# A change to a kernel

A Trainium2 kernel in raw Bass. Each change is traced through the code before it is run; then its result is given, and at the end why.

## The inputs

From the reference program:

~~~python
kernel_name = 'mk_adaln_ffn_d2_seqx_r8_b57a33'
~~~

The reference program's inputs, by name, type and shape:

~~~text
x: float32 [128, 32, 512]
cond_128: float32 [128, 128]
fside_S_0: float32 [32]
L0_cond_weight: float32 [32, 8, 9]
L0_cond_c_weight: float32 [32, 128]
L0_ffn_W_gate: float32 [512, 8]
L0_ffn_b_gate: float32 [8]
L0_ffn_W_e: float32 [8, 512, 512]
L0_ffn_b_e: float32 [8, 512]
L1_cond_W0: float32 [128, 128]
L1_cond_b0: float32 [128]
L1_cond_W1: float32 [128, 128]
L1_cond_b1: float32 [128]
L1_cond_W2: float32 [128, 8]
L1_cond_b2: float32 [8]
L1_cond_weight: float32 [8, 32, 32, 1]
L1_cond_bias_k: float32 [8, 32]
L1_ffn_qweight: int32 [64, 512]
L1_ffn_scales: float32 [512, 1]
L1_ffn_zeros: float32 [512, 1]
L1_ffn_bias: float32 [512]
~~~

## The kernel

This version passes the check below. Parts that the changes do not touch are left out, as marked.

~~~python
from contextlib import ExitStack
import numpy as np
import concourse.bass as bass
from concourse import mybir
F32 = mybir.dt.float32
BF16 = mybir.dt.bfloat16
F32R = mybir.dt.float32r
I32 = mybir.dt.int32
U32 = mybir.dt.uint32
ALU = mybir.AluOpType
ACT = mybir.ActivationFunctionType
AX = mybir.AxisListType
P = 128
N, C, L = 128, 32, 512
SUB = P // C
NG = N // SUB
TAPS, PAD, CG = 9, 4, 8
PH = L // P
B = 32
MH = P // B
SHIFTS = 3
KW = TAPS + 2 * (PH - 1)
E = 8
REGION = P + N * C
NT = (2 * N * C - E) // P + E
SURE = 2 * N * C // P
U = 4
XR = 4
FR = 8
DEPTH = 3
DR = 8
LK = L + 2
NO_PAIR = 1 << 20
EARLY = 8
AHEAD = 4
PRIMED = 4
BLOCKS = N * C // P
RS = B + 2
RK = 2 * B + 6
def live(i, n):
    return not isinstance(i, int) or 0 <= i < n
def wait(eng, sem, value):
    if not isinstance(value, int) or value > 0:
        eng.wait_ge(sem, value)
def stepped(eng, step, first, lo, hi, last):
    assert (hi - lo) % U == 0 and lo % U == 0
    for i in range(first, lo):
        step(i, i % U)
    with eng.Fori(0, (hi - lo) // U) as k:
        base = k * U + lo
        for j in range(U):
            step(base + j, j)
    for i in range(hi, last):
        step(i, i % U)
def unrolled(step, first, last):
    for i in range(first, last):
        step(i, i % U)
def ring_count(i, j, ring):
    return (i - j % ring) * (16 // ring) + 16
def build_program(nc, x, cond, fside, conv_w, ctx_w, w_gate, b_gate, w_e, b_e,
                  w0, b0, w1, b1, w2, b2, mix_w, mix_b, qweight, scales, zeros, bias, out):
    ctx = ExitStack()
    with ctx:
        def sb(name, shape, dt=F32):
            return ctx.enter_context(nc.sbuf_tensor(name, shape, dt))
        def sem(name):
            return ctx.enter_context(nc.semaphore(name))
        def dram(name, shape):
            return nc.dram_tensor(name, shape, F32, kind="Internal").ap()
# ... lines 70 to 80 left out
        token_rows = rows_r[0:RK, :]
        mix_bd = sb("mix_bd", [P, NG, P])
        wq = sb("wq", [P, 4, L], F32R)
        scale_bc = sb("scale_bc", [P, L])
        zero_bc = sb("zero_bc", [P, L])
        bias_bc = sb("bias_bc", [P, L])
        xt = sb("xt", [P, XR, L])
        x_quad = [xt[i * C:(i + 1) * C, :, :] for i in range(XR)]
        ring_a = sb("ring_a", [P, 2, L])
        phases = sb("phases", [P, 2, SUB, P + 2])
        lT = sb("lT", [P, AHEAD, L])
        hT = lT[:, 2:4, :]
        token_list = sb("token_list", [P, U, LK])
        htok = token_list[:, :, 0:L]
        ring_b = sb("ring_b", [P, U, L])
        orow_list = sb("orow_list", [P, 2, LK])
        orow = orow_list[:, :, 0:L]
        ident = sb("ident", [P, P])
        before = sb("before", [P, P], BF16)
        ones = sb("ones", [P, P], BF16)
        wconv = sb("wconv", [P, SHIFTS, PH, C])
        wg = sb("wg", [P, PH, E + P])
        bg_bc = sb("bg_bc", [P, E])
        iota_e = sb("iota_e", [P, E])
        region = sb("region", [P, E])
# ... lines 106 to 199 left out
        bank = [ctx.enter_context(nc.psum_tensor(f"bank{i}", [P, 512], F32)) for i in range(4)]
        ps_both = ctx.enter_context(nc.psum_tensor("bank45", [P, 2, 512], F32))
        bank += [ps_both[:, 0, :], ps_both[:, 1, :]]
        bank += [ctx.enter_context(nc.psum_tensor(f"bank{i}", [P, 512], F32)) for i in (6, 7)]
# ... lines 204 to 209 left out
        pads_ready = sem("pads_ready")
        consts = sem("consts")
        mixbd_zero = sem("mixbd_zero")
# ... lines 213 to 219 left out
        gate_ident = sem("gate_ident")
# ... lines 221 to 225 left out
        we_in = sem("we_in")
        x_in = [sem(f"x_in{i}") for i in range(XR)]
        dve_taps = sem("dve_taps")
        act_taps = sem("act_taps")
        wT_done = sem("wT_done")
        wconv_ready = sem("wconv_ready")
        condT_done = sem("condT_done")
        condT_ready = sem("condT_ready")
        ctx_mm = sem("ctx_mm")
        gate_sum = sem("gate_sum")
        ctx_ready = sem("ctx_ready")
        gbias_ready = sem("gbias_ready")
        deq = sem("deq")
        act_split = sem("act_split")
        dve_split = sem("dve_split")
        conv_done = sem("conv_done")
        hT_ready = sem("hT_ready")
        tok_done = sem("tok_done")
        tok_ready = sem("tok_ready")
        logit_ready = sem("logit_ready")
        top_ready = sem("top_ready")
        topi_ready = sem("topi_ready")
        expert_ready = sem("expert_ready")
        chosen1_ready = sem("chosen1_ready")
        chosen_ready = sem("chosen_ready")
# ... lines 251 to 267 left out
        lT_ready = sem("lT_ready")
# ... lines 269 to 292 left out
        N_CONSTS = 16
        WARM_START = 8
        N_RANK = 10
        N_NIBBLES = N_RANK + 3 + 2 + 4 * 2
        N_DEQ = N_NIBBLES + 3 + 3 + 3
        zeros_t = orow_list[:, 0, :]
        lo1, hi1 = U, NG // 2
        mlp_first = NG - 2 * U
        snap = hi1
        counted = snap - 1
        N_EARLY = 19
        lo2, hi2 = 2 * U, NT // U * U - 2 * U
        block = ctx.enter_context(nc.Block())
        def filled_by(g):
            return EARLY + E * (g + 2)
        def y_of(g):
            return htok[:, g, :] if g < PRIMED else y_t[:, g % U, :]
        def pick_taps(copy, phases_of, taps_ready):
            for t in range(SHIFTS):
                for p in phases_of:
                    k0 = PH * t - p + PH - 1
                    ins = copy(wsel[:, t * PH + p, :, :], wfull[:, :, k0:k0 + PH].rearrange("o i q -> o q i"))
                ins.then_inc(taps_ready, 1)
        def split_phase(copy, q, jq, jb):
            return copy(phases[q * C:(q + 1) * C, jb, :, 1:P + 1],
                        x_quad[jq].rearrange("c s (l q) -> c q s l", q=PH)[:, q, :, :])
        @block.sync
        def _(sp):
            sp.dma_start(x_quad[0], x_sub[0]).then_inc(x_in[0], 16)
            sp.wait_ge(wfull_zero, 1)
            for s in range(2):
                rows = slice(s * CG, (s + 1) * CG)
                sp.dma_start(wfull[rows, rows, PH - 1:PH - 1 + TAPS], conv_w[rows]).then_inc(convw_in, 16)
            sp.dma_start(cond_sb[:, :], cond).then_inc(cond_in, 16)
            sp.dma_start(cw_sb[:, :], ctx_w).then_inc(cond_in, 16)
            for g in range(1, XR):
                sp.dma_start(x_quad[g], x_sub[g]).then_inc(x_in[g], 16)
            for s in range(SUB):
                sp.dma_start(fs_col[s * C:(s + 1) * C, :], fside.rearrange("(c a) -> c a", a=1)).then_inc(fs_in, 16)
            def load_we(e):
                return sp.dma_start(we[:, bass.ds(e, 1), :, :].rearrange("m a p n -> m (a p n)"),
                                    w_e[bass.ds(e, 1)].rearrange("a (m p) n -> m (a p n)", p=PH)).then_inc(we_in, 16)
            def zero_head(e):
                return sp.dma_start(lists_d[bass.ds(e * REGION, P), :], zeros_t).then_inc(head_out, 16)
            sp.wait_ge(consts, N_CONSTS)
            load_we(0)
            zero_head(0)
            with sp.Fori(0, NG // XR - 1) as k:
                for j in range(XR):
                    sp.wait_ge(act_split, k * XR + j + 1)
                    sp.wait_ge(dve_split, k * XR + j + 1)
                    sp.dma_start(x_quad[j], x_sub[bass.ds(k * XR + XR + j, 1)].rearrange("a c s l -> c (a s) l")).then_inc(x_in[j], 16)
                load_we(k + 1)
                zero_head(k + 1)
            sp.wait_ge(early, N_EARLY)
            for j, s in enumerate(scattered):
                sp.wait_ge(s, 32 * len(range(j, counted, U)))
            row_reg = sp.alloc_register("row_reg")
            def list_step(s, j):
                a = s + U
                if live(a, NT):
                    ja = j
                    if isinstance(a, int) and a == EARLY:
                        sp.wait_ge(head_out, 16 * E)
                        for i, scat in enumerate(scattered):
                            sp.wait_ge(scat, 32 * len(range(i, NG, U)))
                        sp.wait_ge(tab_ready, 2)
                    if isinstance(a, int) and a < EARLY:
                        sp.reg_load(row_reg, tab_early[0:1, 0, a:a + 1])
                    else:
                        sp.reg_load(row_reg, tab[0:1, bass.ds(a - EARLY, 1)])
                    row = sp.snap(row_reg, min_val=0, max_val=E * REGION - P)
                    if isinstance(a, int) and a < XR:
                        sp.wait_ge(act_split, NG)
                        sp.wait_ge(dve_split, NG)
                    else:
                        wait(sp, lT_ready, a - XR + 1)
                        wait(sp, pair_ready, a - XR + 1)
                    for mh in range(MH):
                        sp.dma_start(xt[mh * B:(mh + 1) * B, ja, :].rearrange("r (h n) -> r h n", h=MH),
                                     lists_d[bass.ds(row, P), mh * P:(mh + 1) * P].rearrange("(h r) n -> r h n", r=B)
                                     ).then_inc(list_in[ja], 16)
                    sp.dma_start(keys[:, ja, :], lists_d[bass.ds(row, P), L:LK]).then_inc(list_in[ja], 16)
            for s in range(-U, 20):
                list_step(s, s % U)
                if s >= 16:
                    g = s - 16
                    sp.dma_start(htok[:, g, :], x_g[g]).then_inc(x3_in[g % XR], 16)
            stepped(sp, list_step, 20, 20, hi2 - U, NT - U)
            def load_x(a):
                sp.dma_start(xt[:, a % XR, :], x_g[a]).then_inc(x3_in[a % XR], 16)
            def load_pairs(a):
                sp.dma_start(found[:, a % FR, :, :], pairs_g[a]).then_inc(pairs_in[a % FR], 16)
            sp.wait_ge(lT_ready, NT)
            load_x(PRIMED)
            sp.wait_ge(exp_done, NT)
            for g in range(PRIMED, PRIMED + DEPTH):
                for i, done in enumerate(result_out):
                    sp.wait_ge(done, 16 * len(range(i, min(filled_by(g), NT), U)))
                load_pairs(g)
                if g + 1 < PRIMED + DEPTH:
                    load_x(g + 1)
            def row_step(g, j):
                sp.wait_ge(out_ready, g + 1)
                sp.dma_start(out_g[g], orow[:, j % 2, :]).then_inc(out_out[j % 2], 16)
                a = g + PRIMED + DEPTH
                if a < NG:
                    wait(sp, ya_ready, a - XR + 1)
                    load_x(a)
                    wait(sp, y_ready, a - FR + 1)
                    load_pairs(a)
# ... lines 404 to 407 left out
        def _(pool):
# ... lines 409 to 413 left out
            for edge in (0, P + 1):
                pool.memset(phases[:, :, :, edge:edge + 1], 0.0).then_inc(pads_ready, 1)
            for p in range(PH):
                pool.tensor_copy(wg[:, p, E:], ident[:, :]).then_inc(gate_ident, 1)
            pool.memset(before[:, :], 1.0).then_inc(consts, 1)
            pool.wait_ge(consts, 1)
            pool.dma_start(wg[:, :, 0:E], w_gate.rearrange("(m p) e -> m p e", p=PH)).then_inc(gate_in, 16)
            pool.affine_select(out=before[:, :], in_=before[:, :], compare_op=ALU.is_ge, fill=0.0, base=-1,
                               pattern=[[1, P]], channel_multiplier=-1).then_inc(consts, 1)
            pool.memset(ones[:, :], 1.0).then_inc(consts, 1)
            exact = dict(allow_small_or_imprecise_dtypes=True)
            pool.iota(iota_e[:, :], pattern=[[1, E]], base=0, channel_multiplier=0, **exact).then_inc(consts, 1)
            pool.iota(region[:, :], pattern=[[REGION, E]], base=P, channel_multiplier=0, **exact).then_inc(consts, 1)
            pool.iota(base[:, :], pattern=[[REGION, E]], base=P, channel_multiplier=0, **exact).then_inc(consts, 1)
            pool.iota(lane[:, :], pattern=[[0, 1]], base=0, channel_multiplier=1, **exact).then_inc(consts, 1)
            pool.iota(lane_i[:, :], pattern=[[0, 1]], base=0, channel_multiplier=1).then_inc(consts, 1)
            pool.memset(zero_row[:, :], 0.0).then_inc(consts, 1)
            pool.memset(prefix[:, :, :], 0.0).then_inc(consts, 1)
            pool.iota(slot_e[:, :, :], pattern=[[1, EARLY], [0, E]], base=0, channel_multiplier=0, **exact).then_inc(consts, 1)
            pool.memset(one_row[:, :], 1.0).then_inc(consts, 1)
            pool.iota(block_i, pattern=[[1, BLOCKS], [0, E]], base=1, channel_multiplier=0, **exact).then_inc(consts, 1)
            pool.memset(orow_list[:, 0, 0:L], 0.0).then_inc(consts, 1)
            pool.memset(orow_list[:, 0, L:LK], float(NO_PAIR)).then_inc(consts, 1)
            pool.iota(expert_of[:, :, 0:1], pattern=[[2 * P, NG], [0, 1]], base=0, channel_multiplier=2, **exact).then_inc(consts, 1)
            for dst, src in ((w0_sb[:, :], w0), (w1_sb[:, :], w1), (w2_sb[:, :], w2),
                             (b0_sb[:, :], b0.rearrange("(n a) -> n a", a=1)),
                             (b1_sb[:, :], b1.rearrange("(n a) -> n a", a=1)),
                             (b2_bc[:, :], b2.rearrange("(a e) -> a e", a=1).to_broadcast((P, E))),
                             (mixw_sb, mix_w.rearrange("k o i a -> k (o i a)")),
                             (mixb_w[:, :], mix_b)):
                pool.dma_start(dst, src).then_inc(mlp_in, 16)
            pool.memset(mix_bd[:, :, :], 0.0).then_inc(mixbd_zero, 1)
            def scatter_step(g, j):
                wait(pool, tok_ready, g + 1)
                wait(pool, key_ready, g + 1)
                wait(pool, rowi_ready, g + 1)
                pool.sem_inc(scatter_go, 1)
                for k in range(2):
                    pool.indirect_dma_start(lists_d, bass.IndirectOffsetOnAxis(ap=row_i[:, j, k:k + 1], axis=0),
                                            token_list[:, j, :], None, bounds_check=E * REGION - 1,
                                            oob_is_err=False).then_inc(scattered[j], 16)
            stepped(pool, scatter_step, 0, lo1, hi1, NG)
            pool.memset(token_rows.bitcast(F32), 1.0).then_inc(mixb_one, 1)
            for s in range(NT):
                pool.wait_ge(result_ready, s + 1)
                pool.wait_ge(pair_ready, s + 1)
                if s == EARLY:
                    for i, done in enumerate(result_out):
                        pool.wait_ge(done, 16 * len(range(i, EARLY, U)))
                pool.sem_inc(scatter2_go, 1)
                pool.indirect_dma_start(pairs_d, bass.IndirectOffsetOnAxis(ap=pair_i[:, s % DR:s % DR + 1], axis=0),
                                        ring_b[:, s % U, :], None, bounds_check=2 * N * C - 1,
                                        oob_is_err=False).then_inc(result_out[s % U], 16)
                for g in range(PRIMED):
                    if s == filled_by(g) + 2:
                        pool.wait_ge(deq, N_DEQ)
                        for i, done in enumerate(result_out):
                            pool.wait_ge(done, 16 * len(range(i, filled_by(g), U)))
                        wait(pool, y_ready, g - 1)
                        pool.dma_start(pairs_first[:, g % 2, :, :], pairs_g[g]).then_inc(first_in[g], 16)
        @block.scalar
        def _(act):
            act.wait_ge(wfull_zero, 1)
            for s in range(2, C // CG):
                rows = slice(s * CG, (s + 1) * CG)
                act.dma_start(wfull[rows, rows, PH - 1:PH - 1 + TAPS], conv_w[rows]).then_inc(convw_in, 16)
            act.dma_start(bg_bc[:, :], b_gate.rearrange("(a e) -> a e", a=1).to_broadcast((P, E))).then_inc(bg_in, 16)
            act.wait_ge(ident_ready, 2)
            act.copy(g0[:, 0:1], ident[:, 0:1])
            act.wait_ge(convw_in, 16 * (C // CG))
            pick_taps(act.copy, range(PH // 2, PH), act_taps)
            def step1(g, j):
                if live(g, NG):
                    wait(act, conv_done, g + 1)
                    wait(act, tok_done, g - 1)
                    act.copy(hT[:, j % 2, :].rearrange("m (p s o) -> m s p o", p=PH, s=SUB),
                             ps_conv[j % 2][:, :].rearrange("m (s p o) -> m s p o", s=SUB, p=PH)).then_inc(hT_ready, 1)
                a = g + 2
                if live(a, NG):
                    ja = (j + 2) % U
                    wait(act, x_in[ja], ring_count(a, ja, XR))
                    wait(act, conv_done, a - 1)
                    for q in range(PH // 2, PH):
                        ins = split_phase(act.copy, q, ja, j % 2)
                    ins.then_inc(act_split, 1)
                b = g - 2
                if live(b, NG):
                    jb = (j - 2) % U
                    wait(act, expert_ready, b + 1)
                    act.copy(token_list[:, jb, L:LK],
                             expert_of[:, bass.ds(b, 1), 0:2].rearrange("p a k -> p (a k)")).then_inc(key_ready, 1)
                a = g - 1
                if live(a, NG):
                    ja = (j - 1) % U
                    wait(act, partial_ready, a + 1)
                    wait(act, scattered[ja], (a - ja) * (32 // U))
                    if isinstance(g, int) and a == 0:
                        act.wait_ge(ctx_ready, SUB)
                    rows = htok[:, ja, :].rearrange("t (h b q l) -> t b q h l", h=MH, b=2, q=2)
                    for b in range(2):
                        ins = act.activation(rows[:, b, :, :, :],
                                             ps_both[:, b, 0:2 * (E + P)].rearrange("t (q n) -> t q n", q=2)[:, :, E:].rearrange("t q (h l) -> t q h l", h=MH),
                                             ACT.Identity, bias=ctx_col[:, bass.ds(a, 1)])
                    ins.then_inc(tok_ready, 1)
                if isinstance(g, int) and hi1 + 2 <= g < hi1 + 6:
                    e = slice((g - hi1 - 2) * 2, (g - hi1 - 2) * 2 + 2)
                    act.dma_start(be_bc[:, e, :].rearrange("p e n -> p (e n)"),
                                  b_e[e].rearrange("(a e) n -> a (e n)", a=1).to_broadcast((P, 2 * L))).then_inc(be_in, 16)
                if isinstance(g, int) and g >= mlp_first:
# ... lines 523 to 529 left out
                    if g == mlp_first + 3:
                        act.wait_ge(mlp_ev, 5)
                        act.activation(att_x[:, :], att[:, :], ACT.Exp, accum_out=att_s[:, 0:1]).then_inc(mlp_ev, 1)
            act.wait_ge(pads_ready, 2)
            stepped(act, step1, -2, lo1, hi1, NG + 2)
            act.wait_ge(mlp_mm, 7)
            def step2(s, j):
                a = s
                if live(a, NT):
                    wait(act, sum_ready, a + 1)
                    wait(act, result_out[j], (a - j) * (16 // U))
                    act.activation(ring_b[:, j, :], ring_a[:, j % 2, :], ACT.Relu, scale=0.5).then_inc(result_ready, 1)
            def store_mix():
                act.wait_ge(mlp_ev, 11)
                act.wait_ge(mixb_split, 3)
                act.dma_start(mixb_d[0], mixb_hi[:, :].bitcast(F32)).then_inc(mix_out, 16)
                act.dma_start(mixb_d[1], mixb_lo[:, :].bitcast(F32)).then_inc(mix_out, 16)
                act.dma_start(mix_d, mix_sb[:, :, :]).then_inc(mix_out, 16)
            def load_mix_bias():
                act.wait_ge(mix_out, 48)
                act.wait_ge(mixb_one, 1)
                for half in range(2):
                    pair = 2 * B + 2 * half
                    act.dma_start(token_rows[pair:pair + 2, :].bitcast(F32),
                                  mixb_d[half:half + 1].rearrange("a n c -> a (n c)").to_broadcast((2, N * C))).then_inc(mix_in, 16)
            def load_mix(s):
                act.wait_ge(mixbd_zero, 1)
                rows = slice(s * C, (s + 1) * C)
                act.dma_start(mix_bd[rows, :, rows],
                              mix_d.rearrange("(g s) i o -> s i g o", s=SUB)[s]).then_inc(mix_in, 16)
            for s in range(lo2):
                step2(s, s % U)
                act.dma_start(words[s:P:8, :, :], qweight.rearrange("(q w) n -> w q n", q=PH)).then_inc(q_in, 16)
                if s == 1:
                    act.dma_start(scale_bc[:, :], scales.rearrange("n a -> a n").to_broadcast((P, L))).then_inc(q_in, 16)
                if s == 3:
# ... lines 566 to 576 left out
            def step3(g, j):
                if live(g, NG):
                    wait(act, terms_done, g + 1)
                    act.copy(token_rows[0:RS, g * P:(g + 1) * P], ps_terms[j % 2][0:RS, 0:P]).then_inc(thigh_ready, 1)
                a = g + 1
                if live(a, NG):
                    ja = (j + 1) % 2
                    wait(act, mixed_done, a + 1)
                    wait(act, lin_done, a - 1)
                    act.copy(high[:, ja, :], ps_mix[ja][:, :]).then_inc(high_ready, 1)
            stepped(act, step2, 28, 28, hi2, hi2)
            for s in range(hi2, NT):
                step2(s, s % U)
                if s == 60:
                    step3(-1, U - 1)
                if s == 63:
                    step3(0, 0)
            unrolled(step3, 1, NG)
        @block.vector
        def _(dve):
            def split_x(a, ja):
                wait(dve, x_in[ja], ring_count(a, ja, XR))
                wait(dve, conv_done, a - 1)
                for q in range(PH // 2):
                    ins = split_phase(dve.tensor_copy, q, ja, ja % 2)
                ins.then_inc(dve_split, 1)
            dve.memset(wfull[:, :, :], 0.0).then_inc(wfull_zero, 1)
            dve.wait_ge(convw_in, 16 * (C // CG))
            pick_taps(dve.tensor_copy, range(PH // 2), dve_taps)
            split_x(0, 0)
            for t in range(SHIFTS):
                dve.wait_ge(wT_done, t + 1)
                dve.tensor_copy(wconv[:, t, :, :].rearrange("k p o -> k (p o)"), ps_w[t][:, 0:P]).then_inc(wconv_ready, 1)
            dve.wait_ge(condT_done, 2)
            dve.tensor_copy(condT[:, :], ps_misc[:, 0:N]).then_inc(condT_ready, 1)
            dve.tensor_copy(cwT[:, :, :], ps_misc[:, N:N + C].rearrange("k (a c) -> k a c", a=1).to_broadcast((P, SUB, C))).then_inc(condT_ready, 1)
            deqs = [0]
            def deq_step(ins):
                deqs[0] += 1
                ins.then_inc(deq, 1)
                dve.wait_ge(deq, deqs[0])
            def odd_even():
                deq_step(dve.tensor_scalar(odd_i[:, :], lane_i[:, :], 1, None, ALU.bitwise_and))
                deq_step(dve.tensor_copy(odd[:, :], odd_i[:, :]))
                deq_step(dve.tensor_scalar(even[:, :], odd[:, :], -1.0, 1.0, ALU.mult, ALU.add))
            def nibble_shifts():
                dve.wait_ge(q_in, 16 * (8 + 3))
                deq_step(dve.tensor_scalar(nib_shift[:, :], lane_i[:, :], 7, None, ALU.bitwise_and))
                deq_step(dve.tensor_scalar(nib_shift[:, :], nib_shift[:, :], 2, None, ALU.logical_shift_left))
            def nibbles(first):
                nibble = orow[:, 1, :].bitcast(I32)
                for q in (first, first + 1):
                    deq_step(dve.tensor_scalar(nibble, words[:, q, :], nib_shift[:, 0:1], 15, ALU.logical_shift_right, ALU.bitwise_and))
                    deq_step(dve.tensor_copy(wq[:, q, :], nibble))
            def rank_masks():
                deq_step(dve.tensor_scalar(ones_r[:, :], zero_row[:, :], 1.0, None, ALU.add))
                deq_step(dve.tensor_scalar(cls_i[:, :], lane_i[:, :], 1, None, ALU.logical_shift_right))
                deq_step(dve.tensor_copy(cls_p[:, :], cls_i[:, :]))
                deq_step(dve.tensor_scalar(term[:, 3:4], cls_p[:, :], 0.0, -1.0, ALU.is_equal, ALU.mult))
                deq_step(dve.tensor_scalar(term[:, 0:1], cls_p[:, :], float(B // 2), -1.0, ALU.is_equal, ALU.mult))
                deq_step(dve.tensor_tensor(term[:, 0:1], term[:, 0:1], term[:, 3:4], ALU.add))
                deq_step(dve.tensor_scalar(term[:, 1:2], cls_p[:, :], float(B), None, ALU.is_equal))
                deq_step(dve.tensor_scalar(term[:, 3:4], cls_p[:, :], float(B + 1), None, ALU.is_equal))
                deq_step(dve.tensor_tensor(term[:, 1:2], term[:, 1:2], term[:, 3:4], ALU.add))
                deq_step(dve.tensor_scalar(term[:, 2:3], cls_p[:, :], float(B + 2), None, ALU.is_equal))
# ... lines 642 to 644 left out
            def rank_sums():
                dve.wait_ge(colsum_done, 1)
                deq_step(dve.tensor_tensor(full, ps_low[0][0:RK, :], scale_bc[0:RK, :], ALU.mult))
                deq_step(dve.scalar_tensor_tensor(full, zero_bc[0:RK, :], float(-L), full, ALU.mult, ALU.add))
                deq_step(dve.tensor_scalar(full, full, term[0:RK, 1:2], None, ALU.mult))
            def rank_rows():
                deq_step(dve.scalar_tensor_tensor(full, zero_bc[0:RK, :], term[0:RK, 0:1], full, ALU.mult, ALU.add))
                deq_step(dve.scalar_tensor_tensor(full, bias_bc[0:RK, :], term[0:RK, 2:3], full, ALU.mult, ALU.add))
                deq_step(dve.tensor_copy(full_high.bitcast(F32R), full))
            def rank_split():
                deq_step(dve.tensor_tensor(full_low, full, full_high, ALU.subtract))
                deq_step(dve.tensor_scalar(full, full_high, even[0:RK, 0:1], None, ALU.mult))
                deq_step(dve.scalar_tensor_tensor(terms_w[:, :], full_low, odd[0:RK, 0:1], full, ALU.mult, ALU.add))
            split_x(1, 1)
            dve.wait_ge(consts, N_CONSTS)
            def context_columns():
                dve.wait_ge(ctx_mm, 1)
                dve.wait_ge(fs_in, 16 * SUB)
                for s in range(SUB):
                    rows = slice(s * C, (s + 1) * C)
                    dve.tensor_scalar(ctx_col[rows, :], ps_misc[rows, 0:N].rearrange("p (g s) -> p s g", s=SUB)[:, s, :],
                                      fs_col[rows, 0:1], None, ALU.add).then_inc(ctx_ready, 1)
                dve.wait_ge(gate_sum, 1)
                dve.wait_ge(ctx_ready, SUB)
                dve.tensor_tensor(gate_bias[:, :, :], ctx_col[:, :].rearrange("p (g a) -> p g a", a=1).to_broadcast((P, NG, E)),
                                  bank[0][:, 0:E].rearrange("p (a e) -> p a e", a=1).to_broadcast((P, NG, E)), ALU.mult).then_inc(gbias_ready, 1)
                dve.wait_ge(gbias_ready, 1)
                dve.wait_ge(bg_in, 16)
                dve.tensor_tensor(gate_bias[:, :, :], gate_bias[:, :, :],
                                  bg_bc[:, :].rearrange("p (a e) -> p a e", a=1).to_broadcast((P, NG, E)), ALU.add).then_inc(gbias_ready, 1)
# ... lines 675 to 690 left out
            def step1(g, j):
# ... lines 692 to 695 left out
                if live(g, NG):
                    wait(dve, conv_done, g + 1)
                if isinstance(g, int) and g == 0:
                    context_columns()
# ... lines 700 to 733 left out
                if live(a, NG):
                    wait(dve, topi_ready, a + 1)
                    dve.tensor_scalar(expert_of[:, bass.ds(a, 1), 1:3].rearrange("p a k -> p (a k)"), topi[:, 0:2], 0.0, None, ALU.add).then_inc(expert_ready, 1)
                    wait(dve, expert_ready, a + 1)
                    e1, e2 = (expert_of[:, bass.ds(a, 1), 1 + k:2 + k].rearrange("p a k -> p (a k)") for k in range(2))
                    dve.tensor_scalar(chosen1[:, :], iota_e[:, :], e1, None, ALU.is_equal).then_inc(chosen1_ready, 1)
                    wait(dve, chosen1_ready, a + 1)
                    wait(dve, rank_done, a - 3)
                    dve.scalar_tensor_tensor(chosen[:, ja, :], iota_e[:, :], e2, chosen1[:, :], ALU.is_equal, ALU.add).then_inc(chosen_ready, 1)
            n_early = [0]
            def early_op(*stage):
                for ins in stage:
                    ins.then_inc(early, 1)
                n_early[0] += len(stage)
            def early_wait():
                dve.wait_ge(early, n_early[0])
            def early_table(step):
                if step == 0:
                    dve.wait_ge(base_ready, counted)
# ... lines 753 to 790 left out
                             dve.tensor_scalar(slot_expert[:, 0:EARLY], early_sum[:, 1, :], -1.0, None, ALU.add))
            def step1_late(g, j):
                step1(g, j)
                if snap <= g <= snap + 10:
                    early_table(g - snap)
            def transpose_list(a, ja):
                wait(dve, list_in[ja], (a - ja) * (80 // XR) + 80)
                wait(dve, exp_done, a - AHEAD + 1)
                dve.transpose(lT[:, ja, :].rearrange("m (p h r) -> m h p r", p=PH, h=MH),
                              xt[:, ja, :].rearrange("r (h p l) -> r h p l", h=MH, p=PH)).then_inc(lT_ready, 1)
                wait(dve, result_out[ja], 16 * ((a - DR - ja) // U + 1))
                dve.scalar_tensor_tensor(pair_i[:, a % DR:a % DR + 1], keys[:, ja, 1:2], slot_expert[:, a:a + 1],
                                         keys[:, ja, 0:1], ALU.not_equal, ALU.add).then_inc(pair_ready, 1)
            def add_bias(s, j):
                if isinstance(s, int) and s < EARLY:
                    expert = dve.value_load(tab_early[0:1, 1, s:s + 1], min_val=0, max_val=E - 1)
                else:
                    expert = dve.value_load(tab[1:2, bass.ds(s - EARLY, 1)], min_val=0, max_val=E - 1)
                wait(dve, exp_done, s + 1)
                wait(dve, result_ready, s - 1)
                dve.tensor_tensor(ring_a[:, j % 2, :], ps_exp[j % 2][:, :],
                                  be_bc[:, bass.ds(expert, 1), :].rearrange("p a n -> p (a n)"), ALU.add).then_inc(sum_ready, 1)
            stepped(dve, step1, 0, lo1, hi1, hi1)
            for g in range(hi1, NG - 2):
                step1_late(g, g % U)
# ... lines 816 to 831 left out
            def then(*stage):
                for ins in stage:
                    ins.then_inc(table, 1)
                n[0] += len(stage)
                dve.wait_ge(table, n[0])
# ... lines 837 to 865 left out
            def copy_mix(k):
                dve.wait_ge(mlp_mm, 5 + k)
                src = ps_kernels[k][:, :].rearrange("n (o i) -> n i o", i=C)
                dve.tensor_copy(mix_sb[:, :, k * 16:k * 16 + 16], src).then_inc(mlp_ev, 1)
            def split_mix_bias():
                dve.wait_ge(mlp_mm, 7)
                dve.tensor_copy(mixb_sb[:, :], ps_misc[:, 0:C]).then_inc(mixb_split, 1)
                dve.tensor_copy(mixb_hi[:, :], ps_misc[:, 0:C]).then_inc(mixb_split, 1)
                dve.wait_ge(mixb_split, 2)
                dve.tensor_tensor(mixb_lo[:, :], mixb_sb[:, :], mixb_hi[:, :].bitcast(F32), ALU.subtract).then_inc(mixb_split, 1)
# ... lines 876 to 883 left out
            def step2(s, j):
                if live(s + AHEAD - 2, NT):
                    transpose_list(s + AHEAD - 2, (j + AHEAD - 2) % U)
                if isinstance(s, int) and s in side_work:
                    side_work[s]()
                if live(s, NT):
                    add_bias(s, j)
            def step3(g, j):
# ... lines 892 to 897 left out
                if PRIMED <= a < NG:
                    wait(dve, x3_in[ja], ring_count(a, ja, XR))
                    wait(dve, pairs_in[a % FR], (a - PRIMED) // FR * 16 + 16)
                    wait(dve, out_ready, a - 3)
                    dve.tensor_tensor(y_t[:, ja, :], xt[:, ja, :], found[:, a % FR, 0, :], ALU.add).then_inc(ya_ready, 1)
                if live(c, NG):
                    wait(dve, lin_done, c + 1)
# ... lines 905 to 919 left out
            def first_y(g):
                def add_pairs():
                    dve.wait_ge(x3_in[g % XR], 16)
                    dve.wait_ge(first_in[g], 16)
                    dve.tensor_tensor(htok[:, g, :], htok[:, g, :], pairs_first[:, g % 2, 0, :], ALU.add).then_inc(ya_ready, 1)
                    dve.wait_ge(ya_ready, g + 1)
                    dve.scalar_tensor_tensor(htok[:, g, :], htok[:, g, :], 1.0, pairs_first[:, g % 2, 1, :], ALU.mult, ALU.add,
                                             accum_out=ysum[:, g:g + 1]).then_inc(y_ready, 1)
                return add_pairs
            def first_low():
                dve.wait_ge(mix_in, 16 * (2 + SUB))
                step3(-1, U - 1)
            side_work = {6: split_mix_bias, 9: rank_masks, 10: odd_even, 11: nibble_shifts, 12: lambda: nibbles(0), 13: lambda: nibbles(2),
                         17: rank_sums, 18: rank_rows, 19: rank_split, 61: first_low, 64: lambda: step3(0, 0)}
            for g in range(PRIMED):
                side_work[filled_by(g) + 5] = first_y(g)
            unrolled(step2, 6, NT)
            assert deqs[0] == N_DEQ
            unrolled(step3, 1, NG + 2)
        @block.tensor
        def _(pe):
            def warm_up(times):
                for _ in range(times):
                    pe.transpose(bank[0][:, 0:P], ident[:, :], ident[:, :])
            pe.wait_ge(ident_ready, 2)
            warm_up(WARM_START)
            pe.wait_ge(cond_in, 32)
            pe.transpose(ps_misc[:, 0:N], cond_sb[:, :], ident[:, :]).then_inc(condT_done, 1)
            pe.transpose(ps_misc[:, N:N + C], cw_sb[:, :], ident[0:C, 0:C]).then_inc(condT_done, 1)
            for t in range(SHIFTS):
                pe.wait_ge(dve_taps, t + 1)
                pe.wait_ge(act_taps, t + 1)
                for p in range(PH):
                    mm = pe.transpose(ps_w[t][:, p * C:(p + 1) * C],
                                      wsel[:, t * PH + p, :, :].rearrange("o q i -> o (q i)"), ident[0:C, 0:C])
                mm.then_inc(wT_done, 1)
            def context_products():
                pe.wait_ge(condT_ready, 2)
                pe.matmul(ps_misc[:, 0:N], cwT[:, :, :].rearrange("k s c -> k (s c)"), condT[:, :], start=True, stop=True).then_inc(ctx_mm, 1)
                pe.wait_ge(gate_in, 16)
                pe.wait_ge(consts, N_CONSTS)
                for p in range(PH):
                    mm = pe.matmul(bank[0][:, 0:E], one_row[:, 0:1].to_broadcast((P, P)), wg[:, p, 0:E],
                                   start=(p == 0), stop=(p == PH - 1))
                mm.then_inc(gate_sum, 1)
            def mix_layers(step):
                if step == 0:
                    pe.wait_ge(mlp_in, 16 * 8)
                    pe.matmul(ps_misc[:, 0:N], w0_sb[:, :], condT[:, :], start=True, stop=True).then_inc(mlp_mm, 1)
                if step == 1:
                    pe.wait_ge(mlp_ev, 1)
                    pe.matmul(ps_misc[:, 0:N], w1_sb[:, :], g0[:, :], start=True, stop=True).then_inc(mlp_mm, 1)
                if step == 2:
                    pe.wait_ge(mlp_ev, 2)
                    pe.matmul(ps_misc[:, 0:E], g1[:, :], w2_sb[:, :], start=True, stop=True).then_inc(mlp_mm, 1)
                if step == 4:
                    pe.wait_ge(mlp_ev, 8)
                    pe.transpose(ps_misc[0:E, 0:N], att_n[:, :], ident[:, :]).then_inc(mlp_mm, 1)
                if step == NG + 1 - mlp_first:
                    pe.wait_ge(mlp_ev, 9)
                    for k in range(2):
                        pe.matmul(ps_kernels[k][:, :], attT[:, :], mixw_sb[:, k * 512:(k + 1) * 512], start=True, stop=True).then_inc(mlp_mm, 1)
                    pe.matmul(ps_misc[:, 0:C], attT[:, :], mixb_w[:, :], start=True, stop=True).then_inc(mlp_mm, 1)
            def count_ranks(a, ja):
                wait(pe, chosen_ready, a + 1)
                wait(pe, base_ready, a)
                pe.matmul(ps_rank[:, 0:E], before[:, :], chosen[:, ja, :], start=True, stop=True)
                pe.matmul(ps_rank[:, E:2 * E], ones[:, :], chosen[:, ja, :], start=True, stop=True).then_inc(rank_done, 1)
            def gate_and_rows(a, ja):
                wait(pe, hT_ready, a + 1)
                wait(pe, partial_ready, a)
                wait(pe, tok_ready, a)
                if isinstance(a, int) and a == 0:
                    pe.wait_ge(gate_in, 16)
                    pe.wait_ge(gate_ident, PH)
                    pe.wait_ge(consts, N_CONSTS)
                for p in range(PH):
                    cols = slice(p % 2 * (E + P), (p % 2 + 1) * (E + P))
                    mm = pe.matmul(ps_both[:, p // 2, cols], hT[:, ja % 2, p * P:(p + 1) * P], wg[:, p, :], start=True, stop=True)
                mm.then_inc(tok_done, 1)
            def step1(g, j):
                if live(g, NG):
                    wait(pe, act_split, g + 1)
                    wait(pe, dve_split, g + 1)
                    wait(pe, hT_ready, g - 1)
                    if isinstance(g, int) and g == 0:
                        pe.wait_ge(wconv_ready, SHIFTS)
                    for s in range(SUB):
                        for t in range(SHIFTS):
                            mm = pe.matmul(ps_conv[j % 2][:, s * P:(s + 1) * P], phases[:, j % 2, s, t:t + P],
                                           wconv[:, t, :, :].rearrange("k p o -> k (p o)"),
                                           start=(t == 0), stop=(t == SHIFTS - 1))
                    mm.then_inc(conv_done, 1)
                if isinstance(g, int) and g == 0:
                    context_products()
                for_rank = (count_ranks, g - 2, (j - 2) % U)
                for_gate = (gate_and_rows, g - 1, (j - 1) % U)
                last = isinstance(g, int) and g == NG
                for part, a, ja in (for_gate, for_rank) if last else (for_rank, for_gate):
                    if live(a, NG):
# ... lines 1020 to 1023 left out
            def product(s, j):
                if isinstance(s, int) and s < EARLY:
                    expert = pe.value_load(tab_early[0:1, 1, s:s + 1], min_val=0, max_val=E - 1)
                else:
                    expert = pe.value_load(tab[1:2, bass.ds(s - EARLY, 1)], min_val=0, max_val=E - 1)
                wait(pe, lT_ready, s + 1)
                wait(pe, sum_ready, s - 1)
                for p in range(PH):
                    mm = pe.matmul(ps_exp[j % 2][:, :], lT[:, j, p * P:(p + 1) * P],
                                   we[:, bass.ds(expert, 1), p, :].rearrange("m a n -> m (a n)"),
                                   start=(p == 0), stop=(p == PH - 1))
                mm.then_inc(exp_done, 1)
            def step2(s, j):
                if isinstance(s, int) and s >= SURE:
# ... lines 1038 to 1040 left out
                    with pe.Else():
                        pe.wait_ge(exp_done, s)
                        pe.wait_ge(lT_ready, s + 1)
                        pe.sem_inc(exp_done, 1)
                else:
                    product(s, j)
                if isinstance(s, int) and s == 15:
                    pe.wait_ge(deq, N_NIBBLES)
                    for q in range(PH):
                        mm = pe.matmul(ps_low[0][0:RK, :], ones_r[:, :], wq[:, q, :], start=(q == 0), stop=(q == 3))
                    mm.then_inc(colsum_done, 1)
            gate_and_rows(NG - 1, (NG - 1) % U)
            pe.wait_ge(early, N_EARLY)
            pe.wait_ge(we_in, 16 * E)
            product(0, 0)
            count_ranks(NG - 2, (NG - 2) % U)
            product(1, 1)
            count_ranks(NG - 1, (NG - 1) % U)
            mix_layers(NG + 1 - mlp_first)
            for s in range(2, 5):
                product(s, s % U)
            pe.wait_ge(tab_ready, 1)
            pe.transpose(ps_misc[0:3, 256:256 + P], tab_f[:, :], ident[:, :]).then_inc(tab_done, 1)
            pe.matmul(ps_misc[:, 256 + P:256 + 2 * P], tab_f[:, 1:2].to_broadcast((P, P)), ident[:, :], start=True, stop=True).then_inc(tab_done, 1)
            for s in range(5, EARLY):
                product(s, s % U)
            pe.wait_ge(tab_ready, 2)
            def mix_group(a):
                wait(pe, y_ready, a + 1)
                wait(pe, low_ready, a - 1)
                for q in range(4):
                    mm = pe.matmul(ps_mix[a % 2][:, q * P:(q + 1) * P], y_of(a)[:, q * P:(q + 1) * P],
                                   mix_bd[:, a, :], start=True, stop=True)
                mm.then_inc(mixed_done, 1)
            def sum_terms(a):
                wait(pe, tlow_ready, a - 1)
                pe.matmul(ps_terms[a % 2][0:RS, 0:P], ysum[:, a % FR:a % FR + 1].to_broadcast((P, RS)),
                          mix_bd[:, a, :], start=True, stop=True).then_inc(terms_done, 1)
            def step3(g, j):
                a = g + 1
# ... lines 1081 to 1115 left out
_INS = ['x', 'cond_128', 'fside_S_0', 'L0_cond_weight', 'L0_cond_c_weight', 'L0_ffn_W_gate', 'L0_ffn_b_gate',
# ... lines 1117 to 1119 left out
def kernel(**inputs):
# ... lines 1121 to 1124 left out
    for name in _INS:
        a = np.ascontiguousarray(inputs[name])
        arrays[f"in_{name}"] = a
        args.append(nc.dram_tensor(f"in_{name}", a.shape, mybir.dt.from_np(a.dtype), kind="ExternalInput").ap())
    result = nc.dram_tensor("out", (N, C, L), F32, kind="ExternalOutput").ap()
# ... lines 1130 to 1133 left out
~~~

## The check

Each version is built for the chip and then run in the instruction-level simulator with its race detector on. The run must end, and the outputs must be finite and agree with the reference within bounds. A version can fail by a data race, a semaphore race, a deadlock, NaN or inf, wrong values, a read of memory that it has not written, or a refusal by the build. The simulator fills memory that was never written with NaN and refuses most reads of bytes that still belong to an earlier tile. The race detector takes semaphore waits and drains, with what follows from them, as order. Queue order serves between TensorE's matmuls and transposes, except in the row-tile case below; on another engine it does not order a compute instruction's write after an earlier compute instruction's read, whatever the distance. It also counts as data races, when nothing orders them, two engines on one PSUM bank and 32-partition quadrant, reads included; two matmuls from different row tiles of one tiling mode into one bank and quadrant; and two Pool instructions in which different Q7 cores both read or both write the same 16 partitions, the cores being counted from each operand's start partition. A wait on an engine's compute instruction covers its earlier compute instructions. Most reads of SBUF or PSUM bytes last written under another tensor's name are refused, padding included.

## Change 1, to the kernel above

~~~diff
--- before.py
+++ after.py
@@ -93,6 +93,7 @@
         token_list = sb("token_list", [P, U, LK])
         htok = token_list[:, :, 0:L]
         ring_b = sb("ring_b", [P, U, L])
+        first_list = [ring_a[:, 0, :], ring_a[:, 1, :], ring_b[:, 2, :], ring_b[:, 3, :]]
         orow_list = sb("orow_list", [P, 2, LK])
         orow = orow_list[:, :, 0:L]
         ident = sb("ident", [P, P])
@@ -238,6 +239,7 @@
         deq = sem("deq")
         act_split = sem("act_split")
         dve_split = sem("dve_split")
+        pool_split = sem("pool_split")
         conv_done = sem("conv_done")
         hT_ready = sem("hT_ready")
         tok_done = sem("tok_done")
@@ -313,6 +315,8 @@
                     k0 = PH * t - p + PH - 1
                     ins = copy(wsel[:, t * PH + p, :, :], wfull[:, :, k0:k0 + PH].rearrange("o i q -> o q i"))
                 ins.then_inc(taps_ready, 1)
+        def list_of(a, ja):
+            return first_list[a] if isinstance(a, int) and a < len(first_list) else xt[:, ja, :]
         def split_phase(copy, q, jq, jb):
             return copy(phases[q * C:(q + 1) * C, jb, :, 1:P + 1],
                         x_quad[jq].rearrange("c s (l q) -> c q s l", q=PH)[:, q, :, :])
@@ -341,6 +345,7 @@
                 for j in range(XR):
                     sp.wait_ge(act_split, k * XR + j + 1)
                     sp.wait_ge(dve_split, k * XR + j + 1)
+                    sp.wait_ge(pool_split, k * XR + j + 1)
                     sp.dma_start(x_quad[j], x_sub[bass.ds(k * XR + XR + j, 1)].rearrange("a c s l -> c (a s) l")).then_inc(x_in[j], 16)
                 load_we(k + 1)
                 zero_head(k + 1)
@@ -362,14 +367,15 @@
                     else:
                         sp.reg_load(row_reg, tab[0:1, bass.ds(a - EARLY, 1)])
                     row = sp.snap(row_reg, min_val=0, max_val=E * REGION - P)
-                    if isinstance(a, int) and a < XR:
+                    if isinstance(a, int) and a == XR:
                         sp.wait_ge(act_split, NG)
                         sp.wait_ge(dve_split, NG)
-                    else:
+                        sp.wait_ge(pool_split, NG)
+                    if not isinstance(a, int) or a >= XR:
                         wait(sp, lT_ready, a - XR + 1)
                         wait(sp, pair_ready, a - XR + 1)
                     for mh in range(MH):
-                        sp.dma_start(xt[mh * B:(mh + 1) * B, ja, :].rearrange("r (h n) -> r h n", h=MH),
+                        sp.dma_start(list_of(a, ja)[mh * B:(mh + 1) * B, :].rearrange("r (h n) -> r h n", h=MH),
                                      lists_d[bass.ds(row, P), mh * P:(mh + 1) * P].rearrange("(h r) n -> r h n", r=B)
                                      ).then_inc(list_in[ja], 16)
                     sp.dma_start(keys[:, ja, :], lists_d[bass.ds(row, P), L:LK]).then_inc(list_in[ja], 16)
@@ -435,6 +441,15 @@
             pool.memset(orow_list[:, 0, 0:L], 0.0).then_inc(consts, 1)
             pool.memset(orow_list[:, 0, L:LK], float(NO_PAIR)).then_inc(consts, 1)
             pool.iota(expert_of[:, :, 0:1], pattern=[[2 * P, NG], [0, 1]], base=0, channel_multiplier=2, **exact).then_inc(consts, 1)
+            def split_x(a, ja):
+                wait(pool, x_in[ja], ring_count(a, ja, XR))
+                wait(pool, conv_done, a - 1)
+                split_phase(pool.tensor_copy, ja, ja, ja % 2).then_inc(pool_split, 1)
+            pool.wait_ge(consts, N_CONSTS)
+            pool.wait_ge(pads_ready, 2)
+            pool.wait_ge(gate_ident, PH)
+            split_x(0, 0)
+            split_x(1, 1)
             for dst, src in ((w0_sb[:, :], w0), (w1_sb[:, :], w1), (w2_sb[:, :], w2),
                              (b0_sb[:, :], b0.rearrange("(n a) -> n a", a=1)),
                              (b1_sb[:, :], b1.rearrange("(n a) -> n a", a=1)),
@@ -442,8 +457,11 @@
                              (mixw_sb, mix_w.rearrange("k o i a -> k (o i a)")),
                              (mixb_w[:, :], mix_b)):
                 pool.dma_start(dst, src).then_inc(mlp_in, 16)
-            pool.memset(mix_bd[:, :, :], 0.0).then_inc(mixbd_zero, 1)
+            split_x(2, 2)
+            split_x(3, 3)
             def scatter_step(g, j):
+                if live(g + U, NG):
+                    split_x(g + U, j)
                 wait(pool, tok_ready, g + 1)
                 wait(pool, key_ready, g + 1)
                 wait(pool, rowi_ready, g + 1)
@@ -452,7 +470,7 @@
                     pool.indirect_dma_start(lists_d, bass.IndirectOffsetOnAxis(ap=row_i[:, j, k:k + 1], axis=0),
                                             token_list[:, j, :], None, bounds_check=E * REGION - 1,
                                             oob_is_err=False).then_inc(scattered[j], 16)
-            stepped(pool, scatter_step, 0, lo1, hi1, NG)
+            unrolled(scatter_step, 0, NG)
             pool.memset(token_rows.bitcast(F32), 1.0).then_inc(mixb_one, 1)
             for s in range(NT):
                 pool.wait_ge(result_ready, s + 1)
@@ -464,6 +482,10 @@
                 pool.indirect_dma_start(pairs_d, bass.IndirectOffsetOnAxis(ap=pair_i[:, s % DR:s % DR + 1], axis=0),
                                         ring_b[:, s % U, :], None, bounds_check=2 * N * C - 1,
                                         oob_is_err=False).then_inc(result_out[s % U], 16)
+                if s < E:
+                    pool.wait_ge(pool_split, NG)
+                    groups = slice(s * NG // E, (s + 1) * NG // E)
+                    pool.memset(mix_bd[:, groups, :], 0.0).then_inc(mixbd_zero, 1)
                 for g in range(PRIMED):
                     if s == filled_by(g) + 2:
                         pool.wait_ge(deq, N_DEQ)
@@ -493,9 +515,7 @@
                     ja = (j + 2) % U
                     wait(act, x_in[ja], ring_count(a, ja, XR))
                     wait(act, conv_done, a - 1)
-                    for q in range(PH // 2, PH):
-                        ins = split_phase(act.copy, q, ja, j % 2)
-                    ins.then_inc(act_split, 1)
+                    split_phase(act.copy, (ja + 3) % PH, ja, j % 2).then_inc(act_split, 1)
                 b = g - 2
                 if live(b, NG):
                     jb = (j - 2) % U
@@ -553,7 +573,7 @@
                     act.dma_start(token_rows[pair:pair + 2, :].bitcast(F32),
                                   mixb_d[half:half + 1].rearrange("a n c -> a (n c)").to_broadcast((2, N * C))).then_inc(mix_in, 16)
             def load_mix(s):
-                act.wait_ge(mixbd_zero, 1)
+                act.wait_ge(mixbd_zero, E)
                 rows = slice(s * C, (s + 1) * C)
                 act.dma_start(mix_bd[rows, :, rows],
                               mix_d.rearrange("(g s) i o -> s i g o", s=SUB)[s]).then_inc(mix_in, 16)
@@ -597,7 +617,7 @@
             def split_x(a, ja):
                 wait(dve, x_in[ja], ring_count(a, ja, XR))
                 wait(dve, conv_done, a - 1)
-                for q in range(PH // 2):
+                for q in ((ja + 1) % PH, (ja + 2) % PH):
                     ins = split_phase(dve.tensor_copy, q, ja, ja % 2)
                 ins.then_inc(dve_split, 1)
             dve.memset(wfull[:, :, :], 0.0).then_inc(wfull_zero, 1)
@@ -797,7 +817,7 @@
                 wait(dve, list_in[ja], (a - ja) * (80 // XR) + 80)
                 wait(dve, exp_done, a - AHEAD + 1)
                 dve.transpose(lT[:, ja, :].rearrange("m (p h r) -> m h p r", p=PH, h=MH),
-                              xt[:, ja, :].rearrange("r (h p l) -> r h p l", h=MH, p=PH)).then_inc(lT_ready, 1)
+                              list_of(a, ja).rearrange("r (h p l) -> r h p l", h=MH, p=PH)).then_inc(lT_ready, 1)
                 wait(dve, result_out[ja], 16 * ((a - DR - ja) // U + 1))
                 dve.scalar_tensor_tensor(pair_i[:, a % DR:a % DR + 1], keys[:, ja, 1:2], slot_expert[:, a:a + 1],
                                          keys[:, ja, 0:1], ALU.not_equal, ALU.add).then_inc(pair_ready, 1)
@@ -946,6 +966,7 @@
             pe.wait_ge(cond_in, 32)
             pe.transpose(ps_misc[:, 0:N], cond_sb[:, :], ident[:, :]).then_inc(condT_done, 1)
             pe.transpose(ps_misc[:, N:N + C], cw_sb[:, :], ident[0:C, 0:C]).then_inc(condT_done, 1)
+            warm_up(WARM_START // 2)
             for t in range(SHIFTS):
                 pe.wait_ge(dve_taps, t + 1)
                 pe.wait_ge(act_taps, t + 1)
@@ -953,6 +974,7 @@
                     mm = pe.transpose(ps_w[t][:, p * C:(p + 1) * C],
                                       wsel[:, t * PH + p, :, :].rearrange("o q i -> o (q i)"), ident[0:C, 0:C])
                 mm.then_inc(wT_done, 1)
+            warm_up(WARM_START)
             def context_products():
                 pe.wait_ge(condT_ready, 2)
                 pe.matmul(ps_misc[:, 0:N], cwT[:, :, :].rearrange("k s c -> k (s c)"), condT[:, :], start=True, stop=True).then_inc(ctx_mm, 1)
@@ -1001,6 +1023,7 @@
                 if live(g, NG):
                     wait(pe, act_split, g + 1)
                     wait(pe, dve_split, g + 1)
+                    wait(pe, pool_split, g + 1)
                     wait(pe, hT_ready, g - 1)
                     if isinstance(g, int) and g == 0:
                         pe.wait_ge(wconv_ready, SHIFTS)
@@ -1049,6 +1072,7 @@
                     for q in range(PH):
                         mm = pe.matmul(ps_low[0][0:RK, :], ones_r[:, :], wq[:, q, :], start=(q == 0), stop=(q == 3))
                     mm.then_inc(colsum_done, 1)
+            mix_layers(NG + 1 - mlp_first)
             gate_and_rows(NG - 1, (NG - 1) % U)
             pe.wait_ge(early, N_EARLY)
             pe.wait_ge(we_in, 16 * E)
@@ -1056,7 +1080,6 @@
             count_ranks(NG - 2, (NG - 2) % U)
             product(1, 1)
             count_ranks(NG - 1, (NG - 1) % U)
-            mix_layers(NG + 1 - mlp_first)
             for s in range(2, 5):
                 product(s, s % U)
             pe.wait_ge(tab_ready, 1)
~~~

### Trace

1. Hunks in order.
- `first_list`: four [128, 512] views, in `ring_a` slots 0 and 1 and `ring_b` slots 2 and 3.
- `pool_split`: a new semaphore.
- `list_of`: integer lists 0 to 3 use `first_list`, the others use `xt`.
- SP x loop: adds a `pool_split` wait.
- `list_step`: the split waits move to a == 4, and the list destination changes.
- Pool: `split_x` copies one phase. Scatter steps are unrolled, those up to g = 27 each preceded by `split_x(g + U)`.
- The `mix_bd` memset is cut into eight pieces inside the second scatter loop, and `load_mix` waits for 8.
- ACT copies one phase, DVE copies two.
- The DVE transpose reads `list_of`.
- PE: `warm_up(4)` and `warm_up(8)` into `bank[0]`, a `pool_split` wait before conv, and `mix_layers(9)` placed before `gate_and_rows(31)`.

2. Are all four phases of a group written exactly once? With NG = 32 and ja = a % 4, Pool takes ja, DVE takes ja+1 and ja+2, and ACT takes ja+3. For a = 0: 0; 1,2; 3. For a = 5 (ja 1): 1; 2,3; 0. For a = 31: 3; 0,1; 2. The halves are `ja % 2` on Pool and DVE and `j % 2` on ACT, where ja = j+2, so they match. Coverage is complete.

3. Is the Pool copy legal and ordered? Source and destination are both SBUF fp32. The source starts at partition 32*ja and the destination at 32*q with q = ja, so each core reads and writes one aligned block. Group a reuses the half read by conv a-2, and `wait(pool, conv_done, a - 1)` covers that. Conv a-2 had waited for all three split semaphores, so writes by other engines to that half are ordered too. PE gains `wait(pe, pool_split, g + 1)`.

4. Is the source ordered? Pool waits for `ring_count(a, ja, 4)`: 16 for group 0, 32 for group 4, 128 for group 31. SP overwrites `x_quad[j]` only after `pool_split` reaches k*4+j+1, so a later load cannot supply an earlier wait. The semaphore use is sound.

5. Can Pool instructions collide across Q7 cores? The skill's GPSIMD page says consecutive Pool instructions are no barrier between the cores. Startup memsets begin at partition 0, while splits begin at 0, 32, 64 or 96. The new waits are consts 16, pads 2 and gate_ident 4. Counting consts: `before` 1, select 2, `ones` 3, four iotas to 7, `lane_i` 8, `zero_row` 9, `prefix` 10, `slot_e` 11, `one_row` 12, `block_i` 13, two `orow_list` memsets 15, `expert_of` 16. That equals N_CONSTS. Afterwards the `token_rows` memset covers partitions 0 to 69 and could meet split 30 on 64 to 95. Scatter 31 waits for tok_ready 32, which follows hT_ready 32, conv_done 32 and pool_split 32. The `mix_bd` pieces also wait for `pool_split, NG`. Splits of equal ja start at the same partition. No collision remains.

6. Can Pool deadlock? Before scatter g it waits for conv_done g+3, meaning conv g+2. That conv needs pool_split g+3, already given, and hT_ready g+1. PE's earlier gate g needs tok_ready g, meaning tok g-1, whose slot needs scatter g-5 complete. Trips:
- g = 0: split 4 needs conv 2, whose tokens need no scatter.
- g = 10: split 14 needs conv 12, hence tok 9, hence scatter 5, issued earlier.
- g = 27: the last split, 31, needs conv 29.
- g = 28 to 31: none.
SP's load of group g+4 needs pool_split g+1, also earlier. Parts of the DVE `step1` are left out; the printed chain has no cycle.

7. `xt` for the lists. List 4 is the first to write `xt`, at s = 0. SP there waits for all three split semaphores at 32 and for `lT_ready` and `pair_ready` 1. Lists 5 and up follow on SP after those waits. `keys` for lists 0 to 3 are first uses, and later ones still wait for `pair_ready`.

8. `first_list` reuse. `ring_a` slot 0 is rewritten by `add_bias(0)`, which waits for exp_done 1; product 0 waits for lT_ready 1, so transpose 0 has finished. Slot 1 follows with exp_done 2. ACT writes `ring_b` slot 2 at s = 2 after sum_ready 3, hence exp_done 3 and lT_ready 3; slot 3 likewise with 4. Could something else still live there in the first phase? `mixw_sb` is written as a bare view, and ACT waits for `mlp_mm, 7` before writing `ring_b` slot 0, which hints at an overlap with slots 0 and 1. The new lists avoid those two. The view definitions are left out.

9. Did the removed wait protect `hT`, which is `lT[:, 2:4]`? `act_split` 32 is raised in ACT step 29, before hT 30 and 31 exist, so it never ordered transposes 2 and 3 after gates 30 and 31. Nothing is lost. The `early` and `scattered` waits before the first list loads remain. Every caller of lists 0 to 3 on SP passes a Python integer; the Fori starts at s = 20. The printed DVE steps from 6 are integers too.

10. `mix_bd`. The slices s*32//8 give 0:4 up to 28:32, eight increments. `load_mix` waits for 8 and needs result_ready 8 behind Pool's s = 7. An ACT call before its step 7 would hang, and the call sites are left out. ACT's loop over 0 to 7 carries the `qweight` loads. `store_mix` needs `mixb_split` 3 from DVE step 6, and `load_mix` reads what it stores, so a call from about step 7 onward fits. This is open but unlikely to fail.

11. Warm-ups. `bank[0]` is next used by the gate-sum matmul, by PE itself, so queue order serves. If a `ps_w` bank were `bank[0]`, `warm_up(WARM_START)` would write it while DVE reads it. The `ps_w` assignment is left out. `ps_misc` is distinct from `bank[0]`, since both hold live results in `context_products`.

12. `mix_layers(9)` moved. It waits for mlp_ev 9 and writes `ps_kernels` and `ps_misc[:, 0:C]`. Formerly `gate_and_rows(31)` with its hT_ready 32 wait, `early` 19 and chosen_ready 32 came first. If `ps_kernels` were the conv banks, ACT's read of conv 31 would now be unordered; if they are free banks it is fine. The bank map is left out. Could mlp_ev 9 depend on gate 31? The preceding transpose is at g = 28, and its evacuation naturally falls near step 29, before gate 31 is needed. `ps_misc[0:E]` was read before mlp_ev 9. No printed line shows a fault.

13. Weighing. Printed lines close the Pool splits, the phase rotation, the list buffers and the semaphore counts. The riskiest new access within them is the list DMA into `ring_a` and `ring_b`, closed by `wait(dve, exp_done, s + 1)` behind `wait(pe, lT_ready, s + 1)`. The residual risk is a PSUM bank race through the moved `mix_layers` or the second warm-up, then a hang in `load_mix`. The forecast is a pass, with moderate confidence.

Verdict before the run: it passes the check (chance of passing: 66 in 100).

### Result

The version failed with a data race.

~~~text
RaceCondition: Serialization hazard (Pool instruction with Q7 core 0 reading SBUF partitions 96-111 then Pool instruction with Q7 core 6 reading SBUF partitions 96-111): the earlier instruction is Pool instruction #42 and engine Pool is only synchronized with Pool instructions through #41 when the current instruction issues; two Q7 cores both reading, or both writing, the same 16 SBUF partitions at the same time can corrupt data and hang the Pool engine (seen on trn2 hardware). Make the Pool engine wait for the earlier instruction's completion before it issues the current one.
Earlier instruction:
I-1601 :  PL TensorCopy wait:S[conv_done]>=2 out=[dt.float32@phases_set+100361:[[1040, 32], [130, 4], [1, 128]]] in=[dt.float32@xt_set+196611:[[2048, 32], [4, 512]]]  update:S[pool_split]++1
Current instruction:
I-1611 :  PL DMACopy out=[dt.float32@lists_d_set:[[514, 33792], [1, 514]]] in=[dt.float32@token_list_set:[[2056, 128], [1, 514]], dt.int32@row_i_set:[[8, 128], [1, 1]], R[Pool_val_33791_1609]] queue=qPoolDynamic mode=Copy oob_is_err=False cce_op=AluOpType.bypass single_packet=False ant_dge_precooked=False  update:S[scattered0]+=16
~~~

## Why change 1 failed

Another version passed the same check. Against the failing version (the hunks that bear on the fault; 7 others are left out):

~~~diff
--- before.py
+++ after.py
@@ -441,15 +438,6 @@
             pool.memset(orow_list[:, 0, 0:L], 0.0).then_inc(consts, 1)
             pool.memset(orow_list[:, 0, L:LK], float(NO_PAIR)).then_inc(consts, 1)
             pool.iota(expert_of[:, :, 0:1], pattern=[[2 * P, NG], [0, 1]], base=0, channel_multiplier=2, **exact).then_inc(consts, 1)
-            def split_x(a, ja):
-                wait(pool, x_in[ja], ring_count(a, ja, XR))
-                wait(pool, conv_done, a - 1)
-                split_phase(pool.tensor_copy, ja, ja, ja % 2).then_inc(pool_split, 1)
-            pool.wait_ge(consts, N_CONSTS)
-            pool.wait_ge(pads_ready, 2)
-            pool.wait_ge(gate_ident, PH)
-            split_x(0, 0)
-            split_x(1, 1)
             for dst, src in ((w0_sb[:, :], w0), (w1_sb[:, :], w1), (w2_sb[:, :], w2),
                              (b0_sb[:, :], b0.rearrange("(n a) -> n a", a=1)),
                              (b1_sb[:, :], b1.rearrange("(n a) -> n a", a=1)),
@@ -457,11 +445,8 @@
                              (mixw_sb, mix_w.rearrange("k o i a -> k (o i a)")),
                              (mixb_w[:, :], mix_b)):
                 pool.dma_start(dst, src).then_inc(mlp_in, 16)
-            split_x(2, 2)
-            split_x(3, 3)
+            pool.memset(mix_bd[:, :, :], 0.0).then_inc(mixbd_zero, 1)
             def scatter_step(g, j):
-                if live(g + U, NG):
-                    split_x(g + U, j)
                 wait(pool, tok_ready, g + 1)
                 wait(pool, key_ready, g + 1)
                 wait(pool, rowi_ready, g + 1)
@@ -515,7 +496,9 @@
                     ja = (j + 2) % U
                     wait(act, x_in[ja], ring_count(a, ja, XR))
                     wait(act, conv_done, a - 1)
-                    split_phase(act.copy, (ja + 3) % PH, ja, j % 2).then_inc(act_split, 1)
+                    if ja % 2 == 0:
+                        split_phase(act.copy, 2, ja, j % 2)
+                    split_phase(act.copy, 3, ja, j % 2).then_inc(act_split, 1)
                 b = g - 2
                 if live(b, NG):
                     jb = (j - 2) % U
@@ -617,9 +600,13 @@
             def split_x(a, ja):
                 wait(dve, x_in[ja], ring_count(a, ja, XR))
                 wait(dve, conv_done, a - 1)
-                for q in ((ja + 1) % PH, (ja + 2) % PH):
-                    ins = split_phase(dve.tensor_copy, q, ja, ja % 2)
-                ins.then_inc(dve_split, 1)
+                split_phase(dve.tensor_copy, 0, ja, ja % 2)
+                ins = split_phase(dve.tensor_copy, 1, ja, ja % 2)
+                if ja % 2 == 0:
+                    ins.then_inc(dve_split, 1)
+            def split_third(ja):
+                if ja % 2 == 1:
+                    split_phase(dve.tensor_copy, 2, ja, ja % 2).then_inc(dve_split, 1)
             dve.memset(wfull[:, :, :], 0.0).then_inc(wfull_zero, 1)
             dve.wait_ge(convw_in, 16 * (C // CG))
             pick_taps(dve.tensor_copy, range(PH // 2), dve_taps)
@@ -676,6 +663,7 @@
                 deq_step(dve.tensor_scalar(full, full_high, even[0:RK, 0:1], None, ALU.mult))
                 deq_step(dve.scalar_tensor_tensor(terms_w[:, :], full_low, odd[0:RK, 0:1], full, ALU.mult, ALU.add))
             split_x(1, 1)
+            split_third(1)
             dve.wait_ge(consts, N_CONSTS)
             def context_columns():
                 dve.wait_ge(ctx_mm, 1)
@@ -760,6 +748,8 @@
                     wait(dve, chosen1_ready, a + 1)
                     wait(dve, rank_done, a - 3)
                     dve.scalar_tensor_tensor(chosen[:, ja, :], iota_e[:, :], e2, chosen1[:, :], ALU.is_equal, ALU.add).then_inc(chosen_ready, 1)
+                if live(g + 2, NG):
+                    split_third((j + 2) % U)
             n_early = [0]
             def early_op(*stage):
                 for ins in stage:
~~~

The message pairs two Pool instructions. Instruction I-1601, waiting for `conv_done` 2, is `split_x(3, 3)`: a - 1 = 2. Its source `x_quad[3]` starts at partition 96, so core 0 reads partitions 96-111. I-1611 is the first scatter of `scatter_step(0, 0)`. Its operands `token_list` and `row_i` span all 128 partitions, and the message gives 96-111 in this instruction to core 6.

The printed indirect proof of completion that reaches furthest comes through `split_x(4, 0)`. It waits for `conv_done` 3, so for conv 2, which waited for `pool_split` 3. That covers splits 0 to 2, #41 being likely split 2. Nothing before the scatter needs `pool_split` 4. `tok_ready`, `key_ready` and `rowi_ready` at 1 concern group 0. The rule, given by the check and the message, is that two Pool instructions need a wait when different cores read the same 16 partitions. The GPSIMD page agrees that program order is no barrier between cores.

The repair takes the splits off Pool and gives the phases to ACT and DVE. That cures the fault, since no offset-start Pool copy remains.

The message says this hazard was seen on trn2, so on a chip data could be corrupted or the Pool engine could hang if the two overlap. The skill describes a pair of cores generating DMA descriptors, whereas the message has core 6 reading for the DMA.

The trace in hindsight. Step 5 went wrong. It asked the right question and cited the missing barrier, but compared the splits only with startup memsets, `token_rows`, `mix_bd` and each other, then wrote "No collision remains." It never paired a split with `pool.indirect_dma_start`, which is a Pool instruction too. The check speaks of any two Pool instructions with cores counted from the start partition.

Step 3's "each core reads and writes one aligned block" was true inside one copy and hid that a core's partitions change with ja: partition 96 belongs to core 0 there and to core 6 in a start-0 operand. Step 6 already held the needed number. Scatter g follows conv g+2, which proves only `pool_split` g+3. Up to g = 27 that proof leaves splits g+3 and g+4 open at scatter g, and for g = 0 split 3 is one of them.

Step 13 repeated the error of step 5 when it said that the printed lines close the Pool splits. Its doubts about the moved `mix_layers` and the second warm-up were misplaced: both stand in the passing version. The late `load_mix` hang of step 10 is not run; that version restores the single memset.

To carry over. When compute with operands starting at partition 32, 64 or 96 moves to Pool, pair each such instruction with the other Pool instructions, not only its neighbours and indirect DMAs included, and wherever different cores would both read or both write the same 16 partitions, find the wait or explicit drain that proves the earlier one complete.
